# A change to a kernel

A Trainium2 kernel in raw Bass. Each change is traced through the code before it is run; then its result is given, and at the end why.

## The inputs

The reference program's inputs, by name, type and shape:

~~~text
L0_attn_x: float32 [2, 2048, 256]
L0_attn_W_dq: float32 [256, 64]
L0_attn_W_uq: float32 [64, 256]
L0_attn_W_dkv: float32 [256, 64]
L0_attn_W_uk: float32 [64, 256]
L0_attn_W_uv: float32 [64, 256]
L0_attn_W_o: float32 [256, 256]
L0_ffn_ln1_w: float32 [256]
L0_ffn_ln1_b: float32 [256]
L0_ffn_q_w: float32 [256, 256]
L0_ffn_q_b: float32 [256]
L0_ffn_k_w: float32 [256, 256]
L0_ffn_k_b: float32 [256]
L0_ffn_v_w: float32 [256, 256]
L0_ffn_v_b: float32 [256]
L0_ffn_o_w: float32 [256, 256]
L0_ffn_o_b: float32 [256]
L0_ffn_ln2_w: float32 [256]
L0_ffn_ln2_b: float32 [256]
L0_ffn_router_w: float32 [256, 16]
L0_ffn_fc1_w: float32 [16, 256, 1024]
L0_ffn_fc1_b: float32 [16, 1024]
L0_ffn_fc2_w: float32 [16, 1024, 256]
L0_ffn_fc2_b: float32 [16, 256]
~~~

## The kernel

This version passes the check below. Parts that the changes do not touch are left out, as marked.

~~~python
from contextlib import ExitStack
import concourse.bass as bass
from concourse import mybir
ALU = mybir.AluOpType
ACT = mybir.ActivationFunctionType
AX = mybir.AxisListType
F32 = mybir.dt.float32
# ... lines 8 to 13 stand in the diff
H, HD = 16, 16
DC = 64
E, F = 16, 1024
CAP = 2 * (T // E)
EPS = 1e-5
KD = D // P
CH = 512
TPC = CH // P
NCH = T // CH
NTILE = T // P
# ... lines 24 to 28 left out
VW = 32
PAIR_ROWS = 3 * HD
STACK = PAIR_ROWS + PARTS
# ... lines 32 to 37 stand in the diff
    CREDIT = UNITS
    C_UNIT, V_LOW, V_FFN = 4, 13, 15
    QK = list(range(5, 13))
    NQK = len(QK)
    FIRST_NORM, SECOND_NORM = 0, 2
    RING = 8
    with ExitStack() as ctx:
        def sb(name, shape, dt=F32):
            return ctx.enter_context(nc.sbuf_tensor(name, shape, dt))
        def sem(name):
            return ctx.enter_context(nc.semaphore(name))
# ... lines 49 to 55 left out
        none = sb("a_none", [P, 8])
# ... lines 57 to 61 left out
        banks = ctx.enter_context(nc.psum_tensor("a_banks", [P, 8, CH], F32))
# ... lines 63 to 73 left out
        parts_stored = [sem(f"parts_stored{i}") for i in range(RING)]
        v_stored = [sem(f"v_stored{i}") for i in range(2)]
        block = ctx.enter_context(nc.Block())
# ... lines 77 to 81 left out
        def _(sp):
            for n in range(2):
                sp.dma_start(xs[:, n], x_chunks[n]).then_inc(x_in[n], 16)
            for c in range(NCH):
# ... lines 86 to 90 left out
                for a in range(2):
                    group = a * B * HG + b * HG
                    for r in range(NQK // 2 * a, NQK // 2 * (a + 1)):
                        dst, half = (q_dram, k_dram)[r // 2 % 2], r % 2
# ... lines 95 to 100 left out
                for a in (1, 0):
                    group = a * B * HG + b * HG
                    sp.wait_ge(copied, unit(c, (V_FFN, V_LOW)[a] + 1))
                    for hg in range(HG):
                        dst = v_dram[group + hg, cc * CH:(cc + 1) * CH, :].rearrange("(j p) n -> p j n", p=P)
# ... lines 106 to 112 left out
        def _(dve):
# ... lines 114 to 144 left out
            def split(i, u, r):
                c, slot = i * 2 + u, r % RING
                high = parts[:, slot, 0, :].bitcast(F32)
                src = banks[:, QK[r] % 8, :]
# ... lines 149 to 170 left out
        def _(act):
# ... lines 172 to 176 left out
            def chunk(i, u, more):
                c = i * 2 + u
                for k in range(UNITS):
                    src, how = banks[:, k % 8, :], {}
# ... lines 181 to 196 left out
                    else:
                        a = int(k >= V_FFN)
                        half = k - (V_LOW, V_FFN)[a]
# ... lines 200 to 202 left out
                        src = src.rearrange("p (n w) -> p n w", w=HD)
# ... lines 204 to 215 left out
        def _(pe):
            with pe.Fori(0, NCH // 2) as i:
                for u in range(2):
                    c = i * 2 + u
                    for k in range(UNITS):
# ... lines 221 to 232 left out
                        if k < C_UNIT:
                            src = (xn, hn)[k // 2]
# ... lines 235 to 250 left out
                        else:
                            a = int(k >= V_FFN)
                            half = k - (V_LOW, V_FFN)[a]
# ... lines 254 to 280 left out
        for block in range(first, last):
# ... lines 282 to 312 left out
def stage_b(nc, scratch, const):
    xin_dram, q_dram, k_dram, v_dram, ctx_dram, rec_dram = scratch
    SLOTS = 3
    NM, NT, NS = len(ROW_BLOCKS), len(KEY_TILES), GH * len(KEY_TILES)
    NQ = S // CH
    PR = 16
    AHEAD = PR // GH
# ... lines 320 to 326 stand in the diff
    for block in range(NM * G + TURN_AFTER + 1):
        ring.append(("M", block))
# ... lines 329 to 331 left out
    with ExitStack() as ctx:
        def sb(name, shape, dt=F32):
            return ctx.enter_context(nc.sbuf_tensor(name, shape, dt))
        def sem(name):
            return ctx.enter_context(nc.semaphore(name))
# ... lines 337 to 339 left out
        probs = sb("probs", [P, PR, CH])
        pv_sb = sb("pv_sb", [P, 2, S])
        rden = sb("rden", [P, S])
        sums = sb("b_sums", [P, GH * S // P])
        rec = sb("rec", [P, GH * S // P])
        rowmax = sb("rowmax", [P, SLOTS, GH, S // P, NQ])
        negmax = sb("negmax", [P, 2, TILES])
        nparts = sb("nparts", [P, 2, PARTS * TILES], F32R)
        mrows = sb("mrows", [PARTS * TILES, 2, P], F32R)
        unused = sb("unused", [P, GH, CH], BF16)
        dve_pause = sb("dve_pause", [P, GH])
        none = sb("b_none", [P, 8])
        m_banks = ctx.enter_context(nc.psum_tensor("m_banks", [P, MRING, CH], F32))
        s_banks = ctx.enter_context(nc.psum_tensor("s_banks", [P, SRING, CH], F32))
        v_bank = ctx.enter_context(nc.psum_tensor("v_bank", [P, CH], F32))
        loaded = [sem(f"loaded{i}") for i in range(SLOTS)]
# ... lines 356 to 371 left out
        rden_set = sem("rden_set")
        divided = sem("divided")
        biased = sem("b_biased")
        ctx_stored = sem("ctx_stored")
        ones_set = sem("ones_set")
        filled = sem("filled")
        block = ctx.enter_context(nc.Block())
        @block.sync
        def _(sp):
            def load(g):
# ... lines 382 to 386 left out
                for half in range(2):
                    at_row = half * HALF
                    sp.dma_start(qs[at_row:at_row + HD, slot].bitcast(F32), q_rows[half, 0:HD]).then_inc(loaded[slot], 16)
                    sp.dma_start(qs[at_row + HD:at_row + 3 * HD, slot].bitcast(F32), q_rows[half]).then_inc(loaded[slot], 16)
                    sp.dma_start(ks[at_row:at_row + 2 * HD, slot].bitcast(F32), k_rows[half]).then_inc(loaded[slot], 16)
                    sp.dma_start(ks[at_row + 2 * HD:at_row + 3 * HD, slot].bitcast(F32), k_rows[half, 0:HD])\
                        .then_inc(loaded[slot], 16)
                tiles = v_dram[g].rearrange("(k p) n -> p k n", p=P)
                for n in range(0, S // P, S // P // 2):
                    sp.dma_start(vs[:, slot, n:n + S // P // 2], tiles[:, n:n + S // P // 2]).then_inc(loaded[slot], 16)
# ... lines 397 to 408 left out
            def spread(g):
                sp.wait_ge(rec_ready, g + 1)
                sp.dma_start(rec_dram[g].rearrange("h (p f) -> (h p) f", p=VW), rec[:, :]).then_inc(rec_stored, 16)
                sp.wait_ge(rec_stored, 16 * (g + 1))
# ... lines 413 to 419 stand in the diff
                if g < FFN:
                    sp.wait_ge(biased, g + 1)
                else:
                    sp.wait_ge(divided, g + 1)
                for h in range(GH):
                    sp.dma_start(ctx_dram[g, h * HD:(h + 1) * HD, :], rden[h * VW:h * VW + HD, :]).then_inc(ctx_stored, 16)
# ... lines 426 to 433 left out
            for g in range(-1, G + 1):
                for what, group, n in group_order(g):
# ... lines 436 to 440 left out
                        load(group)
                    elif what == "B":
                        spread(group)
                    elif what == "K":
                        store(group)
            sp.wait_ge(ctx_stored, 16 * GH * G)
        @block.gpsimd
# ... lines 448 to 453 stand in the diff
                        turn = NQ * group + n
                        high, low = nparts[:, turn % 2, 0:TILES], nparts[:, turn % 2, TILES:2 * TILES]
                        pool.wait_ge(negmax_ready, turn + 1)
                        if turn >= 2:
                            pool.wait_ge(n_ready, turn - 1)
                        pool.tensor_copy(high, negmax[:, turn % 2, :]).then_inc(split_step, 1)
                        pool.wait_ge(split_step, turn + 1)
                        pool.tensor_tensor(low, negmax[:, turn % 2, :], high.bitcast(F32), ALU.subtract).then_inc(split_ready, 1)
                    elif what == "D":
                        pool.wait_ge(rden_in, 16 * GH * (group + 1))
                        pool.tensor_tensor(rden[:, :], rden[:, :], pv_sb[:, group % 2, :], ALU.mult).then_inc(divided, 1)
                        if group < FFN:
                            pool.wait_ge(divided, group + 1)
                            pool.tensor_scalar(rden[:, :], rden[:, :], const["vb"][:, group % HG:group % HG + 1], None,
# ... lines 468 to 476 stand in the diff
        def _(pe):
            def masked(bank, half):
                rows = slice(half * HALF, (half + 1) * HALF)
                for j in range(2):
                    mask = "later_col" if j == half else "later_col_swapped"
                    ins = pe.matmul(bank[:, j * HALF:(j + 1) * HALF], const[mask][rows, :],
                                    const["identb"][rows, rows], start=False, stop=j == 1)
# ... lines 484 to 493 left out
            def step(g):
                for what, group, n in group_order(g):
                    slot = group % SLOTS
                    if what == "S":
# ... lines 498 to 505 left out
                        rows = slice(h % 2 * HALF, h % 2 * HALF + STACK)
# ... lines 507 to 511 left out
                    elif what == "M":
# ... lines 513 to 516 left out
                        rows = slice(h % 2 * HALF, h % 2 * HALF + PAIR_ROWS)
                        pe.matmul(room(("M", NM * group + n))[:, 0:width], qs[rows, slot, h // 2, t * P:(t + 1) * P],
                                  ks[rows, slot, h // 2, c * CH:c * CH + width], start=True, stop=True).then_inc(m_ready, 1)
# ... lines 520 to 525 left out
                    elif what == "PV":
# ... lines 527 to 531 left out
                        for h in range(GH):
                            rows = slice(h * VW, (h + 1) * VW)
# ... lines 534 to 542 left out
        def _(act):
# ... lines 544 to 569 left out
        def _(dve):
# ... lines 571 to 601 left out
def stage_c(nc, x, scratch, const, keep):
    xn_dram, ctx_dram = scratch
    xt, base, logits = keep
    FRONT, BACK = 4, 3
    SUMS = 4
    with ExitStack() as ctx:
        def sb(name, shape, dt=F32):
            return ctx.enter_context(nc.sbuf_tensor(name, shape, dt))
        def sem(name):
            return ctx.enter_context(nc.semaphore(name))
# ... lines 612 to 616 left out
        xt_now = sb("xt_now", [P, 2, TPC, D])
# ... lines 618 to 622 left out
        none = sb("c_none", [P, 8])
        banks = ctx.enter_context(nc.psum_tensor("c_banks", [P, 8, CH], F32))
# ... lines 625 to 629 left out
        added = sem("c_added")
# ... lines 631 to 634 left out
        xt_kept = sem("xt_kept")
        sums_ready = sem("c_sums_ready")
        block = ctx.enter_context(nc.Block())
# ... lines 638 to 641 left out
        def _(sp):
            for c in range(NCH):
                u, b, cc = c % 2, c // (NCH // B), c % (NCH // B)
                if c >= 2:
                    sp.wait_ge(added, SUMS * c)
                for a in range(2):
                    groups = ctx_dram[(a * B + b) * HG:(a * B + b + 1) * HG, :, cc * CH:(cc + 1) * CH]
                    sp.dma_start(attT[:, u, a], groups.rearrange("(k g) r t -> (g r) k t", k=KD)).then_inc(arrived[u], 16)
                sp.dma_start(xn[:, u], xn_chunks[c]).then_inc(arrived[u], 16)
                sp.dma_start(xs[:, u], x_chunks[c]).then_inc(arrived[u], 16)
        @block.gpsimd
        def _(pool):
            with pool.Fori(0, NCH // 2) as i:
                for u in range(2):
                    c = i * 2 + u
                    pool.wait_ge(arrived[u], i * ARRIVED + ARRIVED)
                    pool.tensor_tensor(xn[:, u], xn[:, u], const["ob"][:, :].unsqueeze(1).to_broadcast([P, TPC, D]),
                                       ALU.add).then_inc(biased, 1)
# ... lines 660 to 666 stand in the diff
            dve.memset(none[:, 2:3], 0.0).then_inc(xt_kept, 2)
            dve.memset(none[:, 3:4], 0.0).then_inc(back_out, BACK)
            with dve.Fori(0, NCH // 2) as i:
                for u in range(2):
                    c = i * 2 + u
                    tiles = i * (2 * TPC) + u * TPC
                    dve.wait_ge(biased, c + 1)
                    dve.wait_ge(sums_ready, c)
                    for half in range(2):
# ... lines 676 to 678 left out
                        dve.tensor_tensor(hidden[:, pair, :], banks[:, TPC + k, :].rearrange("p (j d) -> p j d", d=D),
                                          xn[:, u, pair, :], ALU.add).then_inc(added, 1)
                    dve.wait_ge(added, c * SUMS + (2 + SUMS))
# ... lines 682 to 692 left out
                    dve.wait_ge(xt_kept, c + 1)
# ... lines 694 to 699 left out
                    dve.tensor_tensor(now, now, const["ln2w"][:, :].unsqueeze(1).to_broadcast([P, TPC, D]),
                                      ALU.mult).then_inc(norm_step, 1)
                    dve.wait_ge(norm_step, c * 4 + 4)
                    dve.tensor_tensor(now, now, const["ln2b"][:, :].unsqueeze(1).to_broadcast([P, TPC, D]),
                                      ALU.add).then_inc(xt_ready, 1)
                    dve.wait_ge(sums_ready, c + 1)
                    for half in range(2):
                        k = 2 + half
                        dve.wait_ge(front_ready, c * FRONT + (k + 1))
                        dve.tensor_tensor(base[:, bass.ds(tiles + 2 * half, 2), :],
                                          banks[:, TPC + k, :].rearrange("p (j d) -> p j d", d=D),
                                          sums[:, 2 * half:2 * half + 2, :], ALU.add).then_inc(added, 1)
        @block.scalar
        def _(act):
            def root(c):
                act.wait_ge(var_ready, c + 1)
                act.activation(std[:, :], meanvar[:, :, 1], ACT.Sqrt, bias=const["eps"][:, 0:1]).then_inc(std_ready, 1)
            def back(c, tiles):
                for k in range(BACK):
                    src, out = banks[:, k, :], None
                    if k < KD:
                        out = xtT[:, k, :]
                    else:
                        out = logits[:, bass.ds(tiles, TPC), :]
                        src = src[:, 0:TPC * E].rearrange("p (j e) -> p j e", e=E)
                    act.wait_ge(back_ready, c * BACK + (k + 1))
                    act.activation(out, src, ACT.Copy).then_inc(back_out, 1)
            root(0)
            with act.Fori(0, NCH // 2 - 1) as i:
                for u in range(2):
                    c = i * 2 + (u + 1)
                    back(i * 2 + u, i * (2 * TPC) + u * TPC)
                    root(c)
            back(NCH - 2, (NCH - 2) * TPC)
            root(NCH - 1)
            back(NCH - 1, (NCH - 1) * TPC)
        @block.tensor
        def _(pe):
            def front(i, u):
                c, par = i * 2 + u, u % 2
                for k in range(FRONT):
# ... lines 741 to 743 left out
                    pe.wait_ge(added, c * SUMS + (k + 1))
# ... lines 745 to 771 left out
            with pe.Fori(0, NCH // 2 - 1) as i:
# ... lines 773 to 775 left out
            last_pair = NCH // 2 - 1
            front(last_pair, 1)
# ... lines 778 to 785 stand in the diff
        def sem(name):
            return ctx.enter_context(nc.semaphore(name))
        cube = [P, NTILE, E]
        flat = [P, NTILE]
        probs, other, expert_ids = sb("d_probs", cube), sb("d_other", cube), sb("expert_ids", cube)
        ids_int = sb("ids_int", [P, NTILE * E], mybir.dt.int32)
        mask = [sb(f"mask{n}", cube) for n in range(2)]
        place = [sb(f"place{n}", cube) for n in range(2)]
        total = [sb(f"total{n}", cube) for n in range(2)]
        upto = [sb(f"upto{n}", cube) for n in range(2)]
        kept = [sb(f"kept{n}", cube) for n in range(2)]
        work = sb("d_work", cube)
        top8 = sb("top8", [P, NTILE, 8])
        top8_id = sb("top8_id", [P, NTILE, 8], U32)
        expert = [sb(f"expert{n}", flat) for n in range(2)]
# ... lines 801 to 806 stand in the diff
        step_done = sem("d_step_done")
# ... lines 808 to 817 stand in the diff
            for n in range(2):
                pe.wait_ge(masks_ready, n + 1)
# ... lines 820 to 825 stand in the diff
            act.activation(probs[:, :, :], work[:, :, :], ACT.Exp).then_inc(exped, 1)
# ... lines 827 to 832 stand in the diff
                    pool.indirect_dma_start(out=xin_dram, out_offset=bass.IndirectOffsetOnAxis(ap=scatter_row[n][:, t:t + 1], axis=0),
                                            in_=xt[:, t, :], in_offset=None, bounds_check=E * CAP - 1,
                                            oob_is_err=False).then_inc(scattered, 16)
            pool.wait_ge(scattered, 16 * 2 * NTILE)
        @block.vector
        def _(dve):
            count = [0]
            def settle(ins):
                count[0] += 1
                ins.then_inc(step_done, 1)
                dve.wait_ge(step_done, count[0])
            def wide(a):
                return a.unsqueeze(2).to_broadcast(cube)
# ... lines 846 to 849 left out
            dve.tensor_tensor(work[:, :, :], logits[:, :, :], wide(one[:, :]), ALU.subtract).then_inc(shifted, 1)
# ... lines 851 to 854 left out
            def choose(n):
                src = (probs, other)[n]
# ... lines 857 to 863 left out
                ins = dve.tensor_tensor(mask[n][:, :, :], expert_ids[:, :, :], wide(expert[n][:, :]), ALU.is_equal)
# ... lines 865 to 870 left out
            def find_rows(n):
# ... lines 872 to 885 left out
                settle(dve.tensor_tensor(kept[n][:, :, :], work[:, :, :], mask[n][:, :, :], ALU.mult))
                settle(dve.tensor_reduce(any_kept[n][:, :], kept[n][:, :, :], AX.X, ALU.add))
                settle(dve.tensor_tensor(work[:, :, :], place[n][:, :, :], kept[n][:, :, :], ALU.mult))
                settle(dve.tensor_reduce(slot[n][:, :], work[:, :, :], AX.X, ALU.add))
                settle(dve.tensor_scalar(one[:, :], expert[n][:, :], float(CAP), None, ALU.mult))
                settle(dve.tensor_tensor(one[:, :], one[:, :], slot[n][:, :], ALU.add))
                settle(dve.tensor_scalar(two[:, :], any_kept[n][:, :], -float(E * CAP), float(E * CAP), ALU.mult, ALU.add))
# ... lines 893 to 900 stand in the diff
            for n in range(2):
                settle(dve.tensor_tensor(work[:, :, :], probs[:, :, :], kept[n][:, :, :], ALU.mult))
                settle(dve.tensor_reduce(gates[:, n, :], work[:, :, :], AX.X, ALU.add))
# ... lines 904 to 916 stand in the diff
        def sb(name, shape, dt=F32):
            return ctx.enter_context(nc.sbuf_tensor(name, shape, dt))
        def sem(name):
            return ctx.enter_context(nc.semaphore(name))
        w1 = sb("w1", [P, KD, F])
# ... lines 922 to 928 stand in the diff
        eout = sb("eout", [P, 2, CAP // P, D])
        b2 = sb("b2", [P, E, D])
        none = sb("e_none", [P, 8])
        banks = ctx.enter_context(nc.psum_tensor("e_banks", [P, 8, CAP], F32))
        rows_in = [sem(f"rows_in{i}") for i in range(2)]
# ... lines 934 to 939 left out
        h_ready = sem("h_ready")
        hid_ready = sem("hid_ready")
# ... lines 942 to 948 stand in the diff
            return part.bitcast(F32)
        @block.sync
        def _(sp):
            def load_rows(e, u):
                sp.dma_start(xin[:, u], xin_dram[bass.ds(e * CAP, CAP), :].rearrange("(j p) d -> p j d", p=P)).then_inc(rows_in[u], 16)
            def load_w1(e):
                sp.dma_start(w1[:, :, :], fc1_w[e].rearrange("(h p) f -> p h f", p=P)).then_inc(w1_in, 16)
            def load_w2(e):
                sp.dma_start(w2[:, :, :], fc2_w[e].rearrange("(f p) d -> p f d", p=P)).then_inc(w2_in, 16)
            load_w1(0)
            load_rows(0, 0)
            load_w2(0)
            load_rows(1, 1)
            sp.dma_start(b2[:, :, :], fc2_b.rearrange("(a e) d -> a e d", a=1).to_broadcast([P, E, D])).then_inc(b2_in, 16)
# ... lines 963 to 968 stand in the diff
                    sp.wait_ge(w2_split, i * 4 + 2 * (u + 1))
                    load_w2(i * 2 + (u + 1))
            sp.wait_ge(w1_split, 2 * (E - 1))
            load_w1(E - 1)
            sp.wait_ge(w2_split, 2 * (E - 1))
            load_w2(E - 1)
        @block.gpsimd
# ... lines 976 to 994 stand in the diff
                    cut = slice(half * n, (half + 1) * n)
                    dve.tensor_copy(parts[:, HI, cut, :], whole[:, cut, :]).then_inc(w_high, 1)
                for half in range(2):
                    cut = slice(half * n, (half + 1) * n)
                    dve.wait_ge(w_high, nth * 2 + (half + 1))
                    dve.tensor_tensor(parts[:, LO, cut, :], whole[:, cut, :], f32(parts[:, HI, cut, :]),
                                      ALU.subtract).then_inc(done, 1)
            def prepare(i, u):
                e = i * 2 + u
                for h in range(KD):
# ... lines 1005 to 1010 stand in the diff
            def expert(i, u, more):
                e = i * 2 + u
# ... lines 1013 to 1015 left out
                for f in range(FB):
                    dve.wait_ge(hid_ready, e * FB + (f + 1 + HRING))
                    dve.tensor_tensor(hid_parts[:, LO, f, :], hid[:, f % HRING, :], f32(hid_parts[:, HI, f, :]),
# ... lines 1019 to 1025 stand in the diff
                    src = banks[:, OBANK + n, :].rearrange("p (j d) -> p j d", d=D)
                    bias = b2[:, bass.ds(e, 1), :].to_broadcast([P, 2, D])
                    dve.scalar_tensor_tensor(out=eout[:, u, 2 * n:2 * n + 2, :], in0=src, scalar=KEEP, in1=bias,
                                             op0=ALU.mult, op1=ALU.add).then_inc(added, 1)
            prepare(0, 0)
            with dve.Fori(0, E // 2 - 1) as i:
# ... lines 1032 to 1036 left out
        def _(act):
            def rows(e):
                for h in range(KD):
                    act.wait_ge(turned, e * KD + (h + 1))
                    act.activation(xinT[:, HI, h, :], banks[:, XBANK + h, :], ACT.Copy).then_inc(x_high, 1)
            def expert(i, u, more):
                e = i * 2 + u
                for f in range(FB):
                    bank = banks[:, HBANK + f % HRING, :]
                    bias = const["b1T"][:, bass.ds(e * FB + f, 1)]
                    act.wait_ge(h_ready, e * FB + (f + 1))
                    act.wait_ge(hid_split, e * FB + (f + 1))
                    act.activation(hid_parts[:, HI, f, :], bank, ACT.Gelu, bias=bias)
                    act.activation(hid[:, f % HRING, :], bank, ACT.Gelu, bias=bias).then_inc(hid_ready, 1)
                if more:
                    rows(e + 1)
            rows(0)
            with act.Fori(0, E // 2 - 1) as i:
                for u in range(2):
                    expert(i, u, True)
            expert(E // 2 - 1, 0, True)
            expert(E // 2 - 1, 1, False)
        @block.tensor
        def _(pe):
            def rows(i, u):
                pe.wait_ge(rows_in[u % 2], i * 16 + 16 * (1 + u // 2))
# ... lines 1063 to 1067 left out
            def expert(i, u, more):
# ... lines 1069 to 1081 left out
                for tile in range(CAP // P):
                    n, j = tile // 2, tile % 2
                    if j == 0:
                        pe.wait_ge(added, e * 2 + (n + 1))
# ... lines 1086 to 1096 left out
            rows(0, 0)
            with pe.Fori(0, E // 2 - 1) as i:
                for u in range(2):
# ... lines 1100 to 1150 stand in the diff
            return ctx.enter_context(nc.semaphore(name))
        arrived, blank, made, turned = sem("w_arrived"), sem("w_blank"), sem("w_made"), sem("b1_turned")
        swapped = sem("masks_swapped")
        bank = ctx.enter_context(nc.psum_tensor("w_bank", [P, P], F32))
# ... lines 1155 to 1171 left out
        block = ctx.enter_context(nc.Block())
        @block.sync
        def _(sp):
            sp.wait_ge(blank, 1)
            for dst, src in loads:
                sp.dma_start(dst, src).then_inc(arrived, 16)
            with nc.allow_non_contiguous_dma(reason="short vectors, one value per partition"):
                for dst, src in columns:
                    sp.dma_start(dst, src).then_inc(arrived, 16)
            sp.wait_ge(made, 5)
            for m in ("later_col",):
                for half in range(2):
                    sp.dma_start(const[m + "_swapped"][half * HALF:(half + 1) * HALF, :],
                                 const[m][(1 - half) * HALF:(2 - half) * HALF, :]).then_inc(swapped, 16)
            sp.wait_ge(arrived, ALL)
            sp.wait_ge(swapped, 16 * 2)
        @block.gpsimd
        def _(pool):
            pool.memset(const["ident"][:, :], 0.0)
            pool.memset(const["maskq"][:, :], 0.0)
            pool.memset(const["later_col"][:, :], 0.0)
            pool.memset(const["identb"][:, :], 0.0)
            pool.memset(const["wu"][:, :, :], 0.0)
            pool.memset(const["vb"][:, :], 0.0)
            pool.memset(const["upper"][:, :], 1.0)
            pool.memset(const["eps"][:, :], EPS)
            pool.memset(const["ones"][:, :], 1.0).then_inc(blank, 1)
            pool.wait_ge(blank, 1)
            for m in ("ident", "identb"):
                pool.affine_select(out=const[m][:, :], in_=const[m][:, :], compare_op=ALU.not_equal, fill=1.0, base=0,
                                   pattern=[[-1, P]], channel_multiplier=1).then_inc(made, 1)
            pool.affine_select(out=const["later_col"][:, :], in_=const["later_col"][:, :], compare_op=ALU.is_ge, fill=NEG, base=0,
                               pattern=[[-1, P]], channel_multiplier=1).then_inc(made, 1)
            pool.affine_select(out=const["maskq"][:, CH - P:CH], in_=const["maskq"][:, CH - P:CH], compare_op=ALU.is_ge, fill=NEG, base=0,
                               pattern=[[-1, P]], channel_multiplier=1).then_inc(made, 1)
            pool.affine_select(out=const["upper"][:, :], in_=const["upper"][:, :], compare_op=ALU.is_ge, fill=0.0, base=0,
                               pattern=[[1, P]], channel_multiplier=-1).then_inc(made, 1)
        @block.tensor
        def _(pe):
            pe.wait_ge(arrived, ALL)
            pe.wait_ge(made, 5)
            pe.transpose(bank[:, :], b1_rows[:, :], const["ident"][:, :]).then_inc(turned, 1)
        @block.vector
        def _(dve):
            dve.wait_ge(turned, 1)
            dve.tensor_copy(const["b1T"][:, :], bank[:, :])
def layer(nc, x, w, out):
    xn_dram = nc.dram_tensor("xn_scratch", [T, D], F32).ap()
    q_dram = nc.dram_tensor("q_scratch", [G, GH, PARTS * HD, S], F32).ap()
    k_dram = nc.dram_tensor("k_scratch", [G, GH, PARTS * HD, S], F32).ap()
# ... lines 1222 to 1229 stand in the diff
                  "ln1w": [P, KD], "ln1b": [P, KD], "qb": [P, KD], "kb": [P, KD], "ln2w": [P, D], "ln2b": [P, D],
                  "b1T": [P, E * F // P], "ident": [P, P], "upper": [P, P], "ones": [P, P], "eps": [P, 1], "maskq": [P, CH]}
        const = {n: ctx.enter_context(nc.sbuf_tensor(f"c_{n}", s, F32)) for n, s in shapes.items()}
        for n in ("identb", "later_col", "later_col_swapped"):
            const[n] = ctx.enter_context(nc.sbuf_tensor(f"c_{n}", [P, P], BF16))
        with nc.sbuf_tensor("b1_rows", [E * F // P, P], F32) as b1_rows:
            load_constants(nc, w, const, b1_rows)
        stage_a(nc, x, (xn_dram, q_dram, k_dram, v_dram), const)
        stage_b(nc, (xin_dram, q_dram, k_dram, v_dram, ctx_dram, rec_dram), const)
        with ExitStack() as late:
# ... lines 1240 to 1252 stand in the diff
_INS = {"x": "L0_attn_x", **{n: f"L0_attn_{n}" for n in _ATTN}, **{n: f"L0_ffn_{n}" for n in _FFN}}
def kernel(**inputs):
# ... lines 1255 to 1268 left out
~~~

## The check

Each version is built for the chip and then run in the instruction-level simulator with its race detector on. The run must end, and the outputs must be finite and agree with the reference within bounds. A version can fail by a data race, a semaphore race, a deadlock, NaN or inf, wrong values, a read of memory that it has not written, or a refusal by the build. The simulator fills memory that was never written with NaN and refuses most reads of bytes that still belong to an earlier tile.

## Change 1, to the kernel above

~~~diff
--- before.py
+++ after.py
@@ -8,6 +8,7 @@
 BF16 = mybir.dt.bfloat16
 F32R = mybir.dt.float32r
 U32 = mybir.dt.uint32
+I32 = mybir.dt.int32
 P = 128
 B, S, D = 2, 2048, 256
 T = B * S
@@ -32,6 +33,9 @@
 HALF = P // 2
 SCALE = HD ** -0.5
 KEEP = 1.0 - 0.2
+ROW = D + 8
+TOKEN, GATES = D, D + 1
+SPARE = CAP
 def stage_a(nc, x, scratch, const):
     xn_dram, q_dram, k_dram, v_dram = scratch
     UNITS = 17
@@ -320,7 +324,6 @@
     LOADS = 16 * 10
     MROWS = 16 * PARTS * GH
     ONES = 16 * SLOTS * 2 * PARTS
-    FILLS = E * CAP * D // P // S
     FFN = B * HG
     TILES = GH * TPC
     ring = []
@@ -413,7 +416,7 @@
                 if g > 0:
                     sp.wait_ge(ctx_stored, 16 * GH * g)
                 else:
-                    sp.wait_ge(filled, 16 * FILLS)
+                    sp.wait_ge(filled, 16 * E)
                 for h in range(GH):
                     sp.dma_start(rden[h * VW:h * VW + HD, :], rec_dram[g, h:h + 1, :].to_broadcast([HD, S])).then_inc(rden_in, 16)
             def store(g):
@@ -448,6 +451,9 @@
         def _(pool):
             pool.memset(rden[:, :], 0.0).then_inc(rden_set, 1)
             pool.wait_ge(rden_set, 1)
+            empty = rden[:, 0:CAP // P * ROW].rearrange("p (j r) -> p j r", r=ROW)
+            pool.iota(empty[:, :, TOKEN].bitcast(I32), [[P, CAP // P]], base=T, channel_multiplier=1).then_inc(rden_set, 1)
+            pool.wait_ge(rden_set, 2)
             def step(g):
                 for what, group, n in group_order(g):
                     if what == "N":
@@ -468,9 +474,9 @@
                                                ALU.add).then_inc(biased, 1)
             step(-1)
             pool.wait_ge(p_used, AHEAD + 1)
-            fill = xin_dram.rearrange("(f p r) d -> f p (r d)", f=FILLS, p=P)
-            for n in range(FILLS):
-                pool.dma_start(fill[n], rden[:, :]).then_inc(filled, 16)
+            slots = xin_dram.rearrange("(e j p) d -> e p j d", e=E, p=P)
+            for e in range(E):
+                pool.dma_start(slots[e], empty).then_inc(filled, 16)
             for g in range(G + 1):
                 step(g)
         @block.tensor
@@ -660,7 +666,7 @@
                     pool.wait_ge(added, c * SUMS + (2 + SUMS))
                     pool.tensor_tensor(sums[:, :, :], hidden[:, :, :], xs[:, u], ALU.add).then_inc(sums_ready, 1)
                     pool.wait_ge(xt_ready, c + 1)
-                    pool.tensor_copy(xt[:, bass.ds(i * (2 * TPC) + u * TPC, TPC), :], xt_now[:, u]).then_inc(xt_kept, 1)
+                    pool.tensor_copy(xt[:, bass.ds(i * (2 * TPC) + u * TPC, TPC), 0:D], xt_now[:, u]).then_inc(xt_kept, 1)
         @block.vector
         def _(dve):
             dve.memset(none[:, 1:2], 0.0).then_inc(added, SUMS)
@@ -778,8 +784,8 @@
             back(last_pair, 0)
             back(last_pair, 1)
 def stage_d(nc, scratch, const, keep):
-    xin_dram, = scratch
-    xt, logits, gates, gather_row = keep
+    xin_dram, gates_dram, sum_dram = scratch
+    xt, base, logits = keep
     with ExitStack() as ctx:
         def sb(name, shape, dt=F32):
             return ctx.enter_context(nc.sbuf_tensor(name, shape, dt))
@@ -801,6 +807,7 @@
         slot = [sb(f"slot{n}", flat) for n in range(2)]
         any_kept = [sb(f"any_kept{n}", flat) for n in range(2)]
         one, two, denom = sb("d_one", flat), sb("d_two", flat), sb("denom", flat)
+        gates, all_gates = sb("gates", [P, 2, NTILE]), sb("all_gates", cube)
         scatter_row = [sb(f"scatter_row{n}", flat, U32) for n in range(2)]
         ones_cube = sb("ones_cube", [P, NTILE])
         banks = ctx.enter_context(nc.psum_tensor("d_banks", [P, 4, CH], F32))
@@ -808,10 +815,14 @@
         shifted = sem("d_shifted")
         exped = sem("d_exped")
         ids_ready = sem("ids_ready")
+        named = sem("named")
         masks_ready = sem("masks_ready")
         counted = sem("counted")
         rows_ready = sem("rows_ready")
         scattered = sem("scattered")
+        gates_ready = sem("gates_ready")
+        gates_stored = sem("gates_stored")
+        base_stored = sem("base_stored")
         block = ctx.enter_context(nc.Block())
         @block.tensor
         def _(pe):
@@ -820,6 +831,17 @@
                 m = mask[n][:, :, :].rearrange("p t e -> p (t e)")
                 pe.matmul(banks[:, 2 * n, :], const["upper"][:, :], m, start=True, stop=True)
                 pe.matmul(banks[:, 2 * n + 1, :], const["ones"][:, :], m, start=True, stop=True).then_inc(counted, 1)
+        @block.sync
+        def _(sp):
+            tiles = sum_dram[0:T, :].rearrange("(t p) d -> p t d", p=P)
+            for n in range(4):
+                cut = slice(n * NTILE // 4, (n + 1) * NTILE // 4)
+                sp.dma_start(tiles[:, cut], base[:, cut, :]).then_inc(base_stored, 16)
+            sp.wait_ge(gates_ready, 1)
+            sp.dma_start(gates_dram.rearrange("(p t) e -> p (t e)", p=P),
+                         all_gates[:, :, :].rearrange("p t e -> p (t e)")).then_inc(gates_stored, 16)
+            sp.wait_ge(base_stored, 16 * 4)
+            sp.wait_ge(gates_stored, 16)
         @block.scalar
         def _(act):
             act.wait_ge(shifted, 1)
@@ -827,6 +849,10 @@
         @block.gpsimd
         def _(pool):
             pool.iota(ids_int[:, :], [[0, NTILE], [1, E]], base=0, channel_multiplier=0).then_inc(ids_ready, 1)
+            pool.iota(xt[:, :, TOKEN].bitcast(I32), [[P, NTILE]], base=0, channel_multiplier=1).then_inc(named, 1)
+            pool.iota(xt[:, :, GATES].bitcast(I32), [[1, NTILE]], base=0, channel_multiplier=NTILE).then_inc(named, 1)
+            pool.memset(xt[:, :, GATES + 1:ROW], 0.0).then_inc(named, 1)
+            pool.wait_ge(named, 3)
             for n in range(2):
                 pool.wait_ge(rows_ready, n + 1)
                 for t in range(NTILE):
@@ -893,8 +919,6 @@
                 settle(dve.tensor_tensor(two[:, :], one[:, :], two[:, :], ALU.add))
                 dve.tensor_copy(scatter_row[n][:, :], two[:, :]).then_inc(rows_ready, 1)
                 dve.wait_ge(rows_ready, n + 1)
-                settle(dve.tensor_tensor(two[:, :], one[:, :], any_kept[n][:, :], ALU.mult))
-                settle(dve.tensor_copy(gather_row[:, n, :], two[:, :]))
             for n in range(2):
                 choose(n)
                 find_rows(n)
@@ -904,13 +928,16 @@
             settle(dve.tensor_tensor(denom[:, :], gates[:, 0, :], gates[:, 1, :], ALU.add))
             settle(dve.tensor_scalar(denom[:, :], denom[:, :], 2.0 ** -23, None, ALU.max))
             settle(dve.reciprocal(one[:, :], denom[:, :]))
-            settle(dve.tensor_tensor(gates[:, :, :], gates[:, :, :], one[:, :].unsqueeze(1).to_broadcast([P, 2, NTILE]), ALU.mult))
+            settle(dve.tensor_tensor(work[:, :, :], kept[0][:, :, :], kept[1][:, :, :], ALU.add))
+            settle(dve.tensor_tensor(work[:, :, :], work[:, :, :], probs[:, :, :], ALU.mult))
+            dve.tensor_tensor(all_gates[:, :, :], work[:, :, :], wide(one[:, :]), ALU.mult).then_inc(gates_ready, 1)
 def stage_e(nc, weights, scratch, const):
     fc1_w, fc2_w, fc2_b = weights
-    xin_dram, eout_dram = scratch
+    xin_dram, gates_dram, sum_dram = scratch
     FB = F // P
     XBANK, HBANK, OBANK = 0, KD, KD + 4
     HRING = 4
+    TURN = 16 * (CAP // P)
     HI, LO = 0, 1
     PASSES = ((HI, HI), (HI, LO), (LO, HI))
     with ExitStack() as ctx:
@@ -922,7 +949,10 @@
         w2 = sb("w2", [P, FB, D])
         w1_parts = sb("w1_parts", [P, 2, KD, F], F32R)
         w2_parts = sb("w2_parts", [P, 2, FB, D], F32R)
-        xin = sb("xin", [P, 2, CAP // P, D])
+        xin = sb("xin", [P, 2, CAP // P, ROW])
+        names = sb("names", [P, E, CAP // P, 2], U32)
+        gate_rows = sb("gate_rows", [P, 2, CAP // P, E])
+        scaled = sb("scaled", [P, 2, CAP // P, D])
         xinT = sb("xinT", [P, 2, KD, CAP], F32R)
         hid = sb("e_hid", [P, HRING, CAP])
         hid_parts = sb("hid_parts", [P, 2, FB, CAP], F32R)
@@ -942,7 +972,10 @@
         hid_split = sem("hid_split")
         o_ready = sem("o_ready")
         added = sem("e_added")
-        stored = [sem(f"e_stored{i}") for i in range(2)]
+        named = sem("e_named")
+        gated = [sem(f"gated{i}") for i in range(2)]
+        weighed = sem("weighed")
+        summed = [sem(f"summed{i}") for i in range(2)]
         b2_in, b2_scaled = sem("b2_in"), sem("b2_scaled")
         block = ctx.enter_context(nc.Block())
         def f32(part):
@@ -963,6 +996,7 @@
             with sp.Fori(0, E // 2 - 1) as i:
                 for u in range(2):
                     sp.wait_ge(turned, i * (2 * KD) + KD * (u + 1))
+                    sp.wait_ge(named, i * 2 + (u + 1))
                     load_rows(i * 2 + (u + 2), u)
                     sp.wait_ge(w1_split, i * 4 + 2 * (u + 1))
                     load_w1(i * 2 + (u + 1))
@@ -976,19 +1010,31 @@
         def _(pool):
             pool.wait_ge(b2_in, 16)
             pool.tensor_scalar(b2[:, :, :], b2[:, :, :], KEEP, None, ALU.mult).then_inc(b2_scaled, 1)
-            with pool.Fori(0, E // 2) as i:
-                for u in range(2):
-                    e = i * 2 + u
-                    pool.wait_ge(added, e * 2 + 4)
-                    dst = eout_dram[bass.ds(e * CAP, CAP), :].rearrange("(j p) d -> p j d", p=P)
-                    pool.dma_start(dst, eout[:, u]).then_inc(stored[u], 16)
+            for e in range(E):
+                i, u = e // 2, e % 2
+                pool.wait_ge(named, e + 1)
+                for j in range(CAP // P):
+                    pool.indirect_dma_start(out=gate_rows[:, u, j, :], out_offset=None, in_=gates_dram,
+                                            in_offset=bass.IndirectOffsetOnAxis(ap=names[:, e, j, 1:2], axis=0)).then_inc(gated[u], 16)
+                pool.wait_ge(gated[u], TURN * (i + 1))
+                pool.wait_ge(added, e * 2 + 4)
+                for j in range(CAP // P):
+                    pool.tensor_scalar(scaled[:, u, j, :], eout[:, u, j, :], gate_rows[:, u, j, e:e + 1], None,
+                                       ALU.mult).then_inc(weighed, 1)
+                pool.wait_ge(weighed, (e + 3) * (CAP // P))
+                if e > 0:
+                    pool.wait_ge(summed[1 - u], TURN * (i + u))
+                for j in range(CAP // P):
+                    pool.indirect_dma_start(out=sum_dram, out_offset=bass.IndirectOffsetOnAxis(ap=names[:, e, j, 0:1], axis=0),
+                                            in_=scaled[:, u, j, :], in_offset=None, compute_op=ALU.add).then_inc(summed[u], 16)
             for u in range(2):
-                pool.wait_ge(stored[u], 16 * E // 2)
+                pool.wait_ge(summed[u], TURN * (E // 2))
         @block.vector
         def _(dve):
             dve.memset(none[:, 0:1], 0.0).then_inc(hid_ready, HRING)
             dve.memset(none[:, 1:2], 0.0).then_inc(hid_split, HRING)
             dve.memset(none[:, 2:3], 0.0).then_inc(added, 2)
+            dve.memset(none[:, 3:4], 0.0).then_inc(weighed, 2 * CAP // P)
             def split(whole, parts, nth, done):
                 n = whole.shape[1] // 2
                 for half in range(2):
@@ -1005,6 +1051,8 @@
                     dve.wait_ge(x_high, e * KD + (h + 1))
                     dve.tensor_tensor(xinT[:, LO, h, :], banks[:, XBANK + h, :], f32(xinT[:, HI, h, :]),
                                       ALU.subtract).then_inc(x_split, 1)
+                dve.wait_ge(rows_in[u % 2], i * 16 + 16 * (1 + u // 2))
+                dve.tensor_copy(names[:, bass.ds(e, 1)], xin[:, u % 2, :, TOKEN:GATES + 1].bitcast(U32).unsqueeze(1)).then_inc(named, 1)
                 dve.wait_ge(w1_in, e * 16 + 16)
                 dve.wait_ge(h_ready, e * FB)
                 split(w1, w1_parts, e * 2, w1_split)
@@ -1019,7 +1067,7 @@
                                       ALU.subtract).then_inc(hid_split, 1)
                 if more:
                     prepare(i, u + 1)
-                dve.wait_ge(stored[u], i * 16)
+                dve.wait_ge(weighed, e * (CAP // P) + CAP // P)
                 dve.wait_ge(b2_scaled, 1)
                 for n in range(2):
                     dve.wait_ge(o_ready, e * 2 + (n + 1))
@@ -1100,51 +1148,18 @@
                     expert(i, u, True)
             expert(E // 2 - 1, 0, True)
             expert(E // 2 - 1, 1, False)
-def stage_f(nc, out, eout_dram, keep):
-    base, gates, gather_row = keep
-    RING = 4
+def stage_f(nc, out, sum_dram):
+    PIECES = 8
     with ExitStack() as ctx:
-        def sb(name, shape, dt=F32):
-            return ctx.enter_context(nc.sbuf_tensor(name, shape, dt))
-        def sem(name):
-            return ctx.enter_context(nc.semaphore(name))
-        rows = sb("rows", [P, RING, 2, D])
-        half = sb("half", [P, RING, D])
-        total = sb("f_total", [P, RING, D])
-        gathered = [sem(f"gathered{i}") for i in range(RING)]
-        half_ready = sem("half_ready")
-        total_ready = sem("total_ready")
-        stored = [sem(f"f_stored{i}") for i in range(RING)]
+        stored = ctx.enter_context(nc.semaphore("f_stored"))
         block = ctx.enter_context(nc.Block())
-        out_tiles = out.rearrange("b (t p) d -> (b t) p d", p=P)
-        @block.gpsimd
-        def _(pool):
-            for t in range(NTILE):
-                if t >= RING:
-                    pool.wait_ge(total_ready, t - RING + 1)
-                for n in range(2):
-                    pool.indirect_dma_start(out=rows[:, t % RING, n, :], out_offset=None, in_=eout_dram,
-                                            in_offset=bass.IndirectOffsetOnAxis(ap=gather_row[:, n, t:t + 1], axis=0))\
-                        .then_inc(gathered[t % RING], 16)
-        @block.vector
-        def _(dve):
-            for t in range(NTILE):
-                r = t % RING
-                dve.wait_ge(gathered[r], 32 * (t // RING + 1))
-                dve.scalar_tensor_tensor(out=half[:, r, :], in0=rows[:, r, 0, :], scalar=gates[:, 0, t:t + 1],
-                                         in1=base[:, t, :], op0=ALU.mult, op1=ALU.add).then_inc(half_ready, 1)
-                dve.wait_ge(half_ready, t + 1)
-                if t >= RING:
-                    dve.wait_ge(stored[r], 16 * (t // RING))
-                dve.scalar_tensor_tensor(out=total[:, r, :], in0=rows[:, r, 1, :], scalar=gates[:, 1, t:t + 1],
-                                         in1=half[:, r, :], op0=ALU.mult, op1=ALU.add).then_inc(total_ready, 1)
+        dst = out.rearrange("b s d -> (b s d)").rearrange("(n p w) -> n p w", n=PIECES, p=P)
+        src = sum_dram[0:T, :].rearrange("t d -> (t d)").rearrange("(n p w) -> n p w", n=PIECES, p=P)
         @block.sync
         def _(sp):
-            for t in range(NTILE):
-                sp.wait_ge(total_ready, t + 1)
-                sp.dma_start(out_tiles[t], total[:, t % RING, :]).then_inc(stored[t % RING], 16)
-            for r in range(RING):
-                sp.wait_ge(stored[r], 16 * (NTILE // RING))
+            for n in range(PIECES):
+                sp.dma_start(dst[n], src[n]).then_inc(stored, 16)
+            sp.wait_ge(stored, 16 * PIECES)
 def load_constants(nc, w, const, b1_rows):
     with ExitStack() as ctx:
         def sem(name):
@@ -1222,8 +1237,9 @@
     v_dram = nc.dram_tensor("v_scratch", [G, S, GH * VW], F32).ap()
     ctx_dram = nc.dram_tensor("ctx_scratch", [G, GH * HD, S], F32).ap()
     rec_dram = nc.dram_tensor("rec_scratch", [G, GH, S], F32).ap()
-    xin_dram = nc.dram_tensor("xin_scratch", [E * CAP, D], F32).ap()
-    eout_dram = nc.dram_tensor("eout_scratch", [E * CAP, D], F32).ap()
+    xin_dram = nc.dram_tensor("xin_scratch", [E * CAP, ROW], F32).ap()
+    gates_dram = nc.dram_tensor("gates_scratch", [T, E], F32).ap()
+    sum_dram = nc.dram_tensor("sum_scratch", [T + SPARE, D], F32).ap()
     with ExitStack() as ctx:
         shapes = {"wd": [P, KD, 2 * DC], "wu": [P, 3, D], "qw": [P, KD, D], "kw": [P, KD, D], "vw": [P, KD, D],
                   "ow": [P, KD, D], "Wo": [P, KD, D], "rw": [P, KD, E], "vb": [P, HG], "ob": [P, D],
@@ -1240,13 +1256,11 @@
             def sb(name, shape, dt=F32):
                 return late.enter_context(nc.sbuf_tensor(name, shape, dt))
             base = sb("base", [P, NTILE, D])
-            gates = sb("gates", [P, 2, NTILE])
-            gather_row = sb("gather_row", [P, 2, NTILE], U32)
-            with nc.sbuf_tensor("xt", [P, NTILE, D], F32) as xt, nc.sbuf_tensor("logits", [P, NTILE, E], F32) as logits:
-                stage_c(nc, x, (xn_dram, ctx_dram), const, (xt, base, logits))
-                stage_d(nc, (xin_dram,), const, (xt, logits, gates, gather_row))
-            stage_e(nc, (w["fc1_w"], w["fc2_w"], w["fc2_b"]), (xin_dram, eout_dram), const)
-            stage_f(nc, out, eout_dram, (base, gates, gather_row))
+            xt, logits = sb("xt", [P, NTILE, ROW]), sb("logits", [P, NTILE, E])
+            stage_c(nc, x, (xn_dram, ctx_dram), const, (xt, base, logits))
+            stage_d(nc, (xin_dram, gates_dram, sum_dram), const, (xt, base, logits))
+        stage_e(nc, (w["fc1_w"], w["fc2_w"], w["fc2_b"]), (xin_dram, gates_dram, sum_dram), const)
+        stage_f(nc, out, sum_dram)
 _ATTN = ["W_dq", "W_uq", "W_dkv", "W_uk", "W_uv", "W_o"]
 _FFN = ["ln1_w", "ln1_b", "q_w", "q_b", "k_w", "k_b", "v_w", "v_b", "o_w", "o_b", "ln2_w", "ln2_b", "router_w",
         "fc1_w", "fc1_b", "fc2_w", "fc2_b"]
~~~

### Trace

1. Diff, in order.
   - Constants: `I32`, `ROW` = 264, `TOKEN` = 256, `GATES` = 257, `SPARE` = CAP = 512 (T = 4096, E = 16, NTILE = 32).
   - Stage b: `FILLS` is removed. `spread` waits for `16 * E`. `empty` is a view of `rden`, an iota goes into its token column, and 16 fill DMAs go to `xin_dram`.
   - Stage c: `xt` is written in columns 0:D only.
   - Stage d: base and gates go to DRAM, two iotas and a memset fill the tail of `xt`, `gather_row` goes and `all_gates` comes. New semaphores are `named`, `gates_ready`, `gates_stored` and `base_stored`.
   - Stage e: `names`, `gate_rows`, `scaled`, a wider `xin`, and semaphores `named`, `gated`, `weighed`, `summed`. The pool gathers gates, scales, and scatter-adds into `sum_dram`. `stored` goes.
   - Stage f: eight DRAM-to-DRAM copies.
   - `layer`: new DRAM shapes; stages e and f run after `late` closes.

2. Fill shape. `empty = rden[:, 0:CAP // P * ROW]` takes 4 * 264 = 1056 of 2048 columns. `slots[e]` is [128, 4, 264], and slot row j * 128 + p matches. The iota writes T + 128j + p, from 4096 to 4607, after `pool.wait_ge(rden_set, 1)`; column 257 stays zero. The DMAs follow `rden_set` 2. Sixteen DMAs give 256 = `16 * E`, which `spread(0)` awaits before overwriting `rden`. Closed.

3. Is every column of `xt` written before the scatter? Stage c writes 0:256, the iotas write 256 and 257, and the memset writes 258:264. `pool.wait_ge(named, 3)` precedes the first indirect DMA. The token name is 128t + p, matching `"(t p) d -> p t d"`; the gate name is 32p + t, matching `"(p t) e -> p (t e)"`. Both the row written and the destination row are 264 wide. Closed.

4. Are the gates the same numbers? `work` becomes (kept0 + kept1) * probs, each step settled, then is multiplied by `wide(one)`. `gates` still supplies `denom`. The store waits for `gates_ready` 1, and the queue waits for `gates_stored` and all 64 of `base_stored` before the block ends, so freeing `base` afterwards is safe. Removing `gather_row` takes away only its own two settled operations. Closed.

5. Space. Stages c and d lose 512 bytes of outer gates and rows and gain 1024 in `xt`; stage d adds 256 + 2048. Stage e gains 512 + 512 + 8192 + 256 bytes and loses the 32768 of `base`. Growth is small and the full total cannot be formed, since declarations are left out.

6. `names`. The copy is [P, 1, 4, 2] on both sides, U32 to U32. The Trainium skill says VectorE computes in fp32 and is exact below 2^24; the largest name is 4607. DVE waits `rows_in[u % 2]` at `i * 16 + 16 * (1 + u // 2)`: expert 0 awaits 16 on slot 0, expert 1 16 on slot 1, and expert 2 (i = 0, u = 2) 32 on slot 0. The next load into a slot awaits both `turned` and `named` at e + 1, so `xin` is not overwritten under the copy and the `rows_in` count cannot run ahead. Closed.

7. `weighed`. DVE starts it at `2 * CAP // P` = 8 and pool adds 4 per expert. Pool awaits (e + 3) * 4: 12 after expert 0, 72 after expert 15, which is 8 + 64. DVE awaits 4e + 4 before writing `eout[:, u]`: expert 0 awaits 4, expert 2 awaits 12 (expert 0 scaled), expert 15 awaits 64 (expert 13 scaled). `added` starts at 2, so pool's 2e + 4 means both halves of expert e. No cycle: expert e waits on scaling of e - 2, whose inputs precede it. Closed.

8. `gated` and `gate_rows`. TURN = 64. Expert 2 awaits 128 on slot 0, all eight gathers. Its gathers follow the `weighed` wait of expert 1, hence the reads of expert 0. The scalar column `e:e + 1` lies within 16. All operands of the new GpSimd arithmetic are in SBUF. Closed.

9. `scaled` and the scatter-adds. Does expert 2 overwrite `scaled[:, 0]` while expert 0's DMAs read it? Expert 1 awaited `summed[0]` at 64 * (0 + 1). Expert 3 is covered by expert 2 awaiting `summed[1]` at 64 * 1. Expert 15 awaits `summed[0]` at 512. Thus expert e's adds also follow all adds of e - 1, as the skill's DMA page requires of accumulates to the same bytes. Within one expert, four DMAs are in flight; a token's two choices are assumed to name two experts (the deciding lines in `choose` are left out), and pad names differ by slot, so rows are disjoint. The skill's page places accumulation on SWDGE, which GpSimd is. Ordering closes.

10. Who writes the accumulated bytes first? `out=sum_dram` with `compute_op=ALU.add` reads its destination; the skill's DMA page says an accumulate reads its destination and writes it later. The tensor is declared with `[T + SPARE, D]`, 4608 rows. The only plain writer is `tiles = sum_dram[0:T, :]`, rows 0 to 4095, in four cuts of 8 tiles. Every pad slot is named 4096 to 4607 by the stage b iota. No printed line stores to rows 4096 and up before the adds, and `sum_dram` is made in `layer` and handed only to stages d, e and f; stage d's and stage e's queues are printed where they touch it.

11. Do pad slots survive to that point? There are 16 * 512 = 8192 slots and 8192 choices, so all are filled only if every expert receives exactly 512. Any imbalance drops tokens at one expert and leaves pads at another. For a pad, xin columns are zero, gate name is 0, `gates_dram[0]` is written, and `scaled` is finite. The add then reads a row in 4096..4607 never written, which holds NaN in the simulator, and writes NaN back.

12. Does that reach the output? Stage f's `src = sum_dram[0:T, :]` gives 8 pieces of [128, 1024], covering exactly rows 0 to 4095; the spare rows are never copied out. Later experts' pads reread the spare rows, but only into themselves. So output values stay right; the defect is the read itself, and NaN on the way. Whether the simulator checks the destination read of an accumulating DMA is not settled by the printed code.

13. Stage f: the adds are awaited by `summed[u]` at 64 * 8 = 512 for both slots before the block ends; `stored` reaches 128. Closed.

14. Weighing. Space, semaphores, slots and values close on what is printed. One fault stands: accumulating reads of `sum_dram` rows T to T + SPARE - 1 that nothing initialises, met at the first expert holding a pad slot. The forecast is a refusal as a read of unwritten memory, with NaN on the way as the neighbouring name; a pass remains possible if only outputs are inspected.

Verdict before the run: it reads memory that it has not written, or goes out of bounds (chance of passing: 40 in 100).

### Result

The version passed the check. It also gave the right result on a Trainium2 chip.

## Why change 1 passed

A near version was refused by the build:

~~~text
AssertionError: ran out of SBUF while allocating tensor empty (dt.float32[128, 4, 264]); need 4224B, have 912B (base=228432, top=229344)
  line 1285, in kernel: layer(nc, args.pop("x"), args, out)
  line 1259, in layer: stage_b(nc, (xin_dram, q_dram, k_dram, v_dram, ctx_dram, rec_dram), const)
  line 354, in stage_b: empty = sb("empty", [P, CAP // P, ROW])
  line 337, in sb: return ctx.enter_context(nc.sbuf_tensor(name, shape, dt))
~~~

From that version to this one (the hunks that bear on the fault; 5 others are left out):

~~~diff
--- before.py
+++ after.py
@@ -352,5 +352,4 @@
         unused = sb("unused", [P, GH, CH], BF16)
         dve_pause = sb("dve_pause", [P, GH])
-        empty = sb("empty", [P, CAP // P, ROW])
         none = sb("b_none", [P, 8])
         m_banks = ctx.enter_context(nc.psum_tensor("m_banks", [P, MRING, CH], F32))
@@ -418,4 +416,6 @@
                 if g > 0:
                     sp.wait_ge(ctx_stored, 16 * GH * g)
+                else:
+                    sp.wait_ge(filled, 16 * E)
                 for h in range(GH):
                     sp.dma_start(rden[h * VW:h * VW + HD, :], rec_dram[g, h:h + 1, :].to_broadcast([HD, S])).then_inc(rden_in, 16)
@@ -447,13 +447,12 @@
                     elif what == "K":
                         store(group)
-            sp.wait_ge(filled, 16 * E)
             sp.wait_ge(ctx_stored, 16 * GH * G)
         @block.gpsimd
         def _(pool):
-            pool.memset(empty[:, :, :], 0.0).then_inc(empty_set, 1)
-            pool.wait_ge(empty_set, 1)
-            pool.iota(empty[:, :, TOKEN].bitcast(I32), [[P, CAP // P]], base=T, channel_multiplier=1).then_inc(empty_set, 1)
             pool.memset(rden[:, :], 0.0).then_inc(rden_set, 1)
             pool.wait_ge(rden_set, 1)
+            empty = rden[:, 0:CAP // P * ROW].rearrange("p (j r) -> p j r", r=ROW)
+            pool.iota(empty[:, :, TOKEN].bitcast(I32), [[P, CAP // P]], base=T, channel_multiplier=1).then_inc(rden_set, 1)
+            pool.wait_ge(rden_set, 2)
             def step(g):
                 for what, group, n in group_order(g):
@@ -476,8 +475,7 @@
             step(-1)
             pool.wait_ge(p_used, AHEAD + 1)
-            pool.wait_ge(empty_set, 2)
             slots = xin_dram.rearrange("(e j p) d -> e p j d", e=E, p=P)
             for e in range(E):
-                pool.dma_start(slots[e], empty[:, :, :]).then_inc(filled, 16)
+                pool.dma_start(slots[e], empty).then_inc(filled, 16)
             for g in range(G + 1):
                 step(g)
~~~

The rule, from the message, is that stage b's allocations must fit SBUF: the near version stopped at `empty = sb("empty", [P, CAP // P, ROW])`, needing 4224B with 912B left, 3312B short. That is 4 * 264 * 4 bytes per partition.

This version adds no buffer in stage b. `empty = rden[:, 0:CAP // P * ROW]` uses 1056 of the 2048 columns of the existing `rden`.

The reuse brings a write-after-read risk, because `spread(0)` loads `rec_dram` into `rden`. `sp.wait_ge(filled, 16 * E)` holds those loads for 256, exactly 16 increments from each of 16 fills; the Trainium skill says a DMA's full 16 means its data has landed. Before the fills, `pool.wait_ge(rden_set, 2)` orders memset and iota. The iota leaves token bits in rows the loads skip, but `rden[h * VW:h * VW + HD, :]` stores only the loaded rows.

Downstream, `pool.wait_ge(summed[1 - u], TURN * (i + u))` orders one expert's accumulates after the last, and stage f copies only `sum_dram[0:T, :]`, so whatever pad slots add to the spare rows cannot reach the output.

The trace in hindsight. Step 14 went wrong. It turned "nothing initialises" rows T and above of `sum_dram` into a likely refusal, although step 12 had said the printed code does not settle whether the accumulate's destination read is checked. The passing version does have those unwritten rows. The pass does not show whether a pad slot occurred or whether such a read goes unchecked, and neither was run separately. The containment shown in step 12, `src = sum_dram[0:T, :]`, deserved the greater weight for the output.

Step 5 counted stages c, d and e but not stage b, where the near version failed. The printed line placing `empty` inside `rden` shows zero growth there.

Step 2 found the right wait, but closed without following the iota's bits into the rows of `rden` that `spread` does not overwrite; `rden[h * VW:h * VW + HD, :]` in the store closes that. The counts in steps 6 to 9 hold on recount.

To carry over. When a staging buffer is folded into an existing tile to save SBUF, check the wait before that tile's next writer and whether leftover values in rows it skips can leave the tile. When spare rows absorb unwanted accumulates, check that no later copy includes them.
